# A change to a kernel

A Trainium2 kernel in raw Bass. Each change is traced through the code before it is run; then its result is given, and at the end why.

## The inputs

From the reference program:

~~~python
kernel_name = 'mk_prb_d1_jaxref_r8_6c5516'
~~~

The reference program's inputs, by name, type and shape:

~~~text
L0_attn_hidden_states: float32 [4, 1024, 128]
L0_attn_Wq: float32 [128, 128]
L0_attn_bq: float32 [128]
L0_attn_Wk: float32 [32, 128]
L0_attn_bk: float32 [32]
L0_attn_Wv: float32 [32, 128]
L0_attn_bv: float32 [32]
L0_attn_Wo: float32 [128, 128]
L0_attn_bo: float32 [128]
L0_ffn_w_gate: int32 [384, 128]
L0_ffn_w_up: int32 [384, 128]
L0_ffn_w_down: int32 [128, 384]
~~~

## The kernel

This version passes the check below. Parts that the changes do not touch are left out, as marked.

~~~python
from contextlib import ExitStack
import concourse.bass as bass
from concourse import mybir
F32 = mybir.dt.float32
BF16 = mybir.dt.bfloat16
I32 = mybir.dt.int32
ALU = mybir.AluOpType
ACT = mybir.ActivationFunctionType
AX = mybir.AxisListType
B, T, D = 4, 1024, 128
H, G = 16, 4
HD = D // H
KV = H // G
HID = 384
P = 128
W = 512
NT = T // P
NTT = B * NT
NG = B * KV
PARTS = 3
TERMS = ((0, 3), (24, 2), (40, 1))
MAX_ROW = 48
SCORE_ROW = MAX_ROW + PARTS
E_ROWS = 64
PAIRS = G // 2
NH = T // W
HT = NT // NH
STEPS = NH * NT
SLOTS = 2
HU = G * HT * 2
AU = NH * HU
PER = AU // STEPS
LEAD = 48
S_BANKS = 3
RING = 4
FIRST_RING = 3
SG = G * STEPS
CH = T * B // NG
CT = CH // P
FC = HID // P
VC = 32
SCALE = HD ** -0.5
DEQUANT = 1.0 / 127.0
EPS = 1e-5
C_S0, C_Q, C_K = 0, 2 * D, 4 * D
C_V = C_K + 2 * 32
C_O = C_V + 32
C_ALL = C_O + D
B_S0, B_S1, B_Q, B_V = 0, 2, 4, 6
Q_ROWS = P - HD * KV
PROJECTED = (1, 0, 2, 3)
assert len(PROJECTED) == B
PE_XN, PE_S1, PE_V, PE_VT, PE_Q = (3, 5, 7, 9), (11, 13, 15, 17), (19, 21), (23, 24), tuple(range(26, 42, 2))
NEG_BEHIND = HU + 5
MAX, UP, DOWN, NEG_T, CTX, STAGE, PROJ = "max", "up", "down", "neg_T", "ctx", "stage", "proj"
JOB_AT = {1: (UP, 0), 3: (UP, 1), 5: (NEG_T, 1), 7: (UP, 2), 8: (CTX, 0), 10: (DOWN, 0), 13: (NEG_T, 0), 16: (CTX, 1)}
OUT_AT = (4, 5, 6, 7, 8, 9, 12)
OUTS = 2 * B
def step_order(s, last_group):
    if last_group:
        units = [(MAX, PER * s + LEAD + i) for i in range(PER) if PER * s + LEAD < AU]
        jobs = [JOB_AT[s]] if s in JOB_AT and JOB_AT[s] != (NEG_T, 0) else []
        jobs += [(PROJ, OUT_AT.index(s - 1))] if s - 1 in OUT_AT else []
        jobs += [(STAGE, OUT_AT.index(s))] if s in OUT_AT else []
    else:
        units = [(MAX, PER * s + LEAD + i) for i in range(PER)]
        jobs = [JOB_AT[s]] if s in JOB_AT else []
    return units[:3] + jobs + units[3:]
ORDER = [o for s in range(1, STEPS + 1) for o in step_order(s, False)]
LAST_ORDER = [o for s in range(1, STEPS) for o in step_order(s, True)]
LAST_ORDER += [JOB_AT[STEPS], (STAGE, OUTS - 1), (PROJ, OUTS - 1)]
assert len(ORDER) % RING == 0
def unit(a):
    h, r = divmod(a, AU // NH)
    return h, (1, 0, 3, 2)[r % G], r // (2 * G), r // G % 2
def score_bank(u):
    return u % S_BANKS if u < SG - 1 else 1
def score_before(u):
    return max(v for v in range(-SG, u) if score_bank(v % SG) == score_bank(u))
def attention_swiglu(nc, x, wf, wi, biases, bo, tables, identity, out):
    q_parts = nc.dram_tensor("q_parts", (NG, G, PARTS, HD, T), BF16, kind="Internal").ap()
    k_parts = nc.dram_tensor("k_parts", (NG, PARTS, HD, T), BF16, kind="Internal").ap()
    with ExitStack() as ctx:
        def sb(name, shape, dt=F32):
            return ctx.enter_context(nc.sbuf_tensor(name, shape, dt))
        def sem(name):
            return ctx.enter_context(nc.semaphore(name))
        def sems(name, n=2):
            return [sem(f"{name}{i}") for i in range(n)]
        ident = sb("ident", [P, P])
        ident16 = sb("ident16", [P, P], BF16)
# ... lines 92 to 94 left out
        bias_sb = sb("bias_sb", [P, B_V + 1])
        bo_sb = sb("bo_sb", [P, D])
        rope = sb("rope", [P, 2, T])
        y_all = sb("y_all", [P, NTT, D])
        xn_T = sb("xn_T", [P, B * T])
        ctx_all = sb("ctx_all", [P, NT, NG, G * HD])
        v_all = sb("v_all", [P, NT, NG, HD])
        v_grp = [sb(f"v_grp{i}", [P, NT, VC]) for i in range(2)]
        qa = [sb(f"qa{i}", [P, PAIRS, T], BF16) for i in range(2)]
        ka = [sb(f"ka{i}", [P, T], BF16) for i in range(2)]
        qc = [sb(f"qc{i}", [P, NH, PAIRS, W], BF16) for i in range(2)]
        kc = [sb(f"kc{i}", [P, T], BF16) for i in range(2)]
        probs = sb("probs", [P, SLOTS, G, W])
        acc_sb = sb("acc_sb", [P, NH, W])
        mx = sb("mx", [P, NH, G * HT, 2])
        row_max = sb("row_max", [P, G * HT])
        rest = sb("rest", [P, G * HT])
        neg_max = sb("neg_max", [P, 2 * 2, PARTS, PAIRS * HT], BF16)
        neg_max_T = sb("neg_max_T", [PARTS * G * HT, P], BF16)
        th = sb("th", [P, FC, CH])
        gated = sb("gated", [P, FC, CH])
        hid = sb("hid", [P, FC, CH])
        rec = sb("rec", [P, NH, HT, G])
        stats = sb("stats", [P, NTT, 6])
        mv = sb("mv", [P, NTT, 2])
        ve = sb("ve", [P, NTT])
        sd = sb("sd", [P, NTT])
        rc = sb("rc", [P, NTT])
        nw = sb("nw", [P, NTT])
        rstd = sb("rstd", [P, NTT])
        shift = sb("shift", [P, NTT])
        xn = sb("xn", [P, B, NT, D])
        t1, t2 = (probs[:, 0, 2 * i:2 * i + 2, :].rearrange("p a c -> p (a c)") for i in range(2))
# ... lines 128 to 135 left out
        acc_ps = ctx.enter_context(nc.psum_tensor("acc_ps", [P, W], F32))
        banks = ctx.enter_context(nc.psum_tensor("banks", [P, S_BANKS + RING, W], F32))
        s_ps = banks[:, 0:4, :].rearrange("p (n h) w -> p n h w", n=2)
        xnt_banks = (banks[:, 0, :], acc_ps[:, :])
        def bank(slot):
            return banks[:, S_BANKS + (slot + PER) % RING, :]
        def first_bank(slot):
            return banks[:, 4 + (slot - LEAD - 1) % FIRST_RING, :]
        def first_slot(a):
            return a + (a > NEG_BEHIND)
        x_in = sems("x_in", B)
# ... lines 147 to 149 left out
        ones_set = sem("ones_set")
# ... lines 151 to 171 left out
        q_stored = sem("q_stored")
        k_stored = sems("k_stored")
        q_stored_too = sems("q_stored_too")
        vt_ps = sem("vt_ps")
        vt_done = sem("vt_done")
        v_ps = sem("v_ps")
        v_done = sem("v_done")
        w_done = sem("w_done")
        id_done = sem("id_done")
        bo_added = sem("bo_added")
        qa_loaded = sems("qa_loaded")
        qc_loaded = sems("qc_loaded")
        v_grp_done = sem("v_grp_done")
        a_ready = sem("a_ready")
        max_done = sem("max_done")
        neg_step = sem("neg_step")
        neg_T_ps = sem("neg_T_ps")
        neg_T_done = sem("neg_T_done")
        neg_loaded = sem("neg_loaded")
        scores_ready = sem("scores_ready")
        exp_done = sem("exp_done")
        pv_done = sem("pv_done")
        acc_copied = sem("acc_copied")
        ffn_up = sem("ffn_up")
        tanh_done = sem("tanh_done")
        gated_done = sem("gated_done")
        hid_done = sem("hid_done")
        ffn_down = sem("ffn_down")
        y_done = sem("y_done")
        ctx_ps = sem("ctx_ps")
        rec_done = sem("rec_done")
        normed = sem("normed")
        ctx_T_ps = sem("ctx_T_ps")
        ctx_T_done = sem("ctx_T_done")
        o_ps = sem("o_ps")
        o_done = sem("o_done")
        out_stored = sem("out_stored")
        NEG = 5
        NEG_ROWS = PARTS * PAIRS * HT
        Q_STEPS = 7
        DMAS = 16 * 2 * 2 * PARTS
        DMAS_C = 16 * 2 * (NH + 1) * PARTS
        block = ctx.enter_context(nc.Block())
        def context_half(g, h):
            return ctx_all[:, h * HT:(h + 1) * HT, g, :].rearrange("p t (j d) -> p t j d", j=G)
        def normalise(eng, ops, b, done, halves=1):
            for t in range(NT):
                n = b * NT + t
                last = ops.tensor_scalar(xn[:, b, t, :], y_all[:, n, :], rstd[:, n:n + 1], shift[:, n:n + 1],
                                         ALU.mult, ALU.add)
                if (t + 1) % (NT // halves) == 0:
                    last.then_inc(done, 1)
        HALF = [slice(h * W, (h + 1) * W) for h in range(2)]
        @block.sync
        def _(sp):
# ... lines 227 to 229 left out
            def load_k(g, k_buf, loaded):
                for e in range(2):
                    for c, (row, n) in enumerate(TERMS):
                        sp.dma_start(k_buf[e * E_ROWS + row:e * E_ROWS + row + n * HD, :],
                                     k_parts[g, c, :, :].unsqueeze(0).to_broadcast([n, HD, T])).then_inc(loaded, 16)
            def load_q(g, q_buf, loaded):
                for e in range(2):
                    heads = q_parts[g].rearrange("(a e) n d t -> e (n d) a t", e=2)[e]
                    for row, n in TERMS:
                        rows = slice(e * E_ROWS + row, e * E_ROWS + row + n * HD)
                        q_rows = heads[0:n * HD, :, :]
                        if q_buf in qa:
                            sp.dma_start(q_buf[rows, :, :], q_rows).then_inc(loaded, 16)
                        else:
                            for h in range(NH):
                                sp.dma_start(q_buf[rows, h, :, :],
                                             q_rows[:, :, h * W:(h + 1) * W]).then_inc(loaded, 16)
            def load_parts(g, q_buf, k_buf, loaded):
                load_k(g, k_buf, loaded)
                load_q(g, q_buf, loaded)
            def load_neg(g, h, par):
                sp.wait_ge(neg_T_done, NH * g + h + 1)
                for e in range(2):
                    rows = qc[par][e * E_ROWS + MAX_ROW:e * E_ROWS + SCORE_ROW, h, :, :]
                    sp.dma_start(rows.rearrange("n a c -> n (a c)"),
                                 neg_max_T[e * NEG_ROWS:(e + 1) * NEG_ROWS, :]).then_inc(neg_loaded, 16)
# ... lines 256 to 258 left out
            for n in range(PARTS):
                sp.dma_start(q_parts[0:KV - 1, :, n, :, :].rearrange("g j d t -> (g j) d t"),
                             part[0:Q_ROWS, 0, n, :]).then_inc(q_stored_too[0], 16)
            sp.wait_ge(ones_set, 4)
            sp.wait_ge(k_stored[0], 16 * PARTS)
            load_k(0, ka[0], qa_loaded[0])
# ... lines 265 to 269 left out
            for n in range(PARTS):
                sp.dma_start(k_parts[KV:NG, n, :, :], part[P - Q_ROWS:P, 1, n, :]).then_inc(k_stored[1], 16)
            for n in range(PARTS):
                sp.dma_start(q_parts[KV - 1, :, n, :, :], part[0:P - Q_ROWS, 1, n, :]).then_inc(q_stored_too[1], 16)
            sp.wait_ge(k_stored[1], 16 * PARTS)
            sp.wait_ge(q_stored_too[1], 16 * PARTS)
            load_parts(1, qa[1], ka[1], qa_loaded[1])
            def group(g, par, left):
                if left > 1:
                    sp.wait_ge(pv_done, STEPS * g + SLOTS)
                    load_parts(g + 1, qc[1 - par], kc[1 - par], qc_loaded[1 - par])
                load_neg(g, 1, par)
                if left > 2:
                    sp.wait_ge(a_ready, AU * (g + 1))
                    load_parts(g + 2, qa[par], ka[par], qa_loaded[par])
                if left > 1:
                    load_neg(g + 1, 0, 1 - par)
            with sp.Fori(0, NG // 2 - 1) as pair:
                group(pair * 2, 0, 3)
                group(pair * 2 + 1, 1, 3)
            group(NG - 2, 0, 2)
            group(NG - 1, 1, 1)
            for u in range(OUTS):
                sp.wait_ge(o_done, u + 1)
                sp.dma_start(out[u // 2, (u % 2) * W:(u % 2 + 1) * W, :].rearrange("(t p) d -> p t d", p=P),
                             y_all[:, u * HT:(u + 1) * HT, :]).then_inc(out_stored, 16)
            sp.wait_ge(out_stored, 16 * OUTS)
        @block.gpsimd
        def _(pool):
            for i in range(2):
                for e in range(2):
                    nc.gpsimd.memset(kc[i][e * E_ROWS + 32:(e + 1) * E_ROWS, :], 1.0).then_inc(ones_set, 1)
            pool.wait_ge(ones_set, 4)
            pool.sem_inc(q_stored, 1)
            for b, n in ((1, 2), (2, 3)):
                pool.wait_ge(rstd_done, n)
                normalise(pool, nc.gpsimd, b, xn_done_pool)
            def split_later(i):
                slot, n = (i + 1) % 2, Q_STEPS * i
                rows, twin = (raw[i][:, k, :] for k in range(2))
                pool.wait_ge(raw_done, 2 * PROJECTED.index(i) + 2)
                nc.gpsimd.tensor_tensor(rows, rows, rope[:, 0, :], ALU.mult).then_inc(q_step, 1)
                nc.gpsimd.tensor_tensor(twin, twin, rope[:, 1, :], ALU.mult).then_inc(q_step, 1)
                pool.wait_ge(q_step, n + 2)
                nc.gpsimd.tensor_tensor(rows, rows, twin, ALU.add).then_inc(q_step, 1)
                if i in (1, 2):
                    pool.wait_ge(k_stored[i - 1], 16 * PARTS)
                    pool.wait_ge(q_stored_too[i - 1], 16 * PARTS)
                pool.wait_ge(q_step, n + 3)
                nc.gpsimd.tensor_copy(part[:, slot, 0, :], rows).then_inc(q_step, 1)
                pool.wait_ge(q_step, n + 4)
                nc.gpsimd.tensor_tensor(twin, rows, part[:, slot, 0, :], ALU.subtract).then_inc(q_step, 1)
                pool.wait_ge(q_step, n + 5)
                nc.gpsimd.tensor_copy(part[:, slot, 1, :], twin).then_inc(q_step, 1)
                pool.wait_ge(q_step, n + 6)
                nc.gpsimd.tensor_tensor(part[:, slot, 2, :], twin, part[:, slot, 1, :],
                                        ALU.subtract).then_inc(q_step, 1)
                pool.wait_ge(q_step, n + 7)
            pool.wait_ge(const_in, 48)
            split_later(0)
            def copy_v(g, par):
                nc.gpsimd.tensor_copy(v_grp[par][:, :, 0:HD], v_all[:, :, g, :]).then_inc(v_grp_done, 1)
            pool.wait_ge(ones_done, 2)
            pool.wait_ge(v_done, 1)
            copy_v(0, 0)
            copy_v(1, 1)
            pool.wait_ge(xn_done, 2)
            pool.wait_ge(xn_done_act, 1)
            for b in range(B):
                nc.gpsimd.tensor_tensor(y_all[:, b * NT:(b + 1) * NT, :], y_all[:, b * NT:(b + 1) * NT, :],
                                        bo_sb[:, :].unsqueeze(1).to_broadcast([P, NT, D]),
                                        ALU.add).then_inc(bo_added, 1)
            for b in range(1, B):
                split_later(b)
                for n in range(PARTS):
                    pool.dma_start(q_parts[b * KV:(b + 1) * KV, :, n, :, :].rearrange("g j d t -> (g j) d t"),
                                   part[:, (b + 1) % 2, n, :]).then_inc(q_dma, 16)
                pool.wait_ge(q_dma, 16 * PARTS * b)
                pool.sem_inc(q_stored, 2)
            def group(g, par):
                pool.wait_ge(pv_done, STEPS * (g + 1) + SLOTS)
                copy_v(g + 2, par)
            with pool.Fori(0, NG // 2 - 1) as pair:
                group(pair * 2, 0)
                group(pair * 2 + 1, 1)
        @block.scalar
        def _(act):
            act.dma_start(ident[:, :], identity).then_inc(w_in, 16)
            act.dma_start(wf_sb[:, :], wf).then_inc(w_in, 16)
            act.dma_start(bias_sb[:, :], biases).then_inc(const_in, 16)
            act.dma_start(rope[:, :, :], tables).then_inc(const_in, 16)
            act.dma_start(bo_sb[:, :], bo.partition_broadcast(P)).then_inc(const_in, 16)
            act.dma_start(wi_sb[:, :], wi).then_inc(ffn_in, 16)
            act.sem_inc(exp_done, G)
            def root(tiles, n):
                act.wait_ge(stat, n)
                nc.scalar.activation(sd[:, tiles], ve[:, tiles], ACT.Sqrt).then_inc(sd_done, 1)
            def copy_xn_T(b):
                for h in range(2):
                    act.wait_ge(xnt_ps, 2 * b + h + 1)
                    nc.scalar.activation(xn_T[:, b * T + h * W:b * T + (h + 1) * W], xnt_banks[h],
                                         ACT.Copy).then_inc(xnt_done, 1)
            def split_high(h):
                act.wait_ge(rope_sum, h + 1)
                nc.scalar.activation(part[:, 0, 0, HALF[h]], rot[:, HALF[h]], ACT.Copy).then_inc(part_hi, 1)
            def split_mid(h):
                act.wait_ge(part_res, h + 1)
                nc.scalar.activation(part[:, 0, 1, HALF[h]], res[:, HALF[h]], ACT.Copy).then_inc(part_mid, 1)
            def copy_later(i, n):
                col = (B_Q if i else B_S1) + n
                act.wait_ge(q_ps, 2 * PROJECTED.index(i) + n + 1)
                nc.scalar.activation(raw[i][:, n, :], s_ps[:, n, :, :].rearrange("p a c -> p (a c)"), ACT.Identity,
                                     bias=bias_sb[:, col:col + 1]).then_inc(raw_done, 1)
            def copy_neg(g, h, ps):
                act.wait_ge(neg_T_ps, NH * g + h + 1)
                nc.scalar.activation(neg_max_T[:, :], ps.bitcast(BF16)[0:PARTS * G * HT, 0:P],
                                     ACT.Copy).then_inc(neg_T_done, 1)
            def exps(g, s, heads):
                for j in heads:
                    if j == 0:
                        act.wait_ge(pv_done, STEPS * g + s + 1)
                    act.wait_ge(scores_ready, SG * g + G * s + j + 1)
                    nc.scalar.activation(probs[:, s % SLOTS, j, :], banks[:, score_bank(G * s + j), :], ACT.Exp,
                                         scale=SCALE).then_inc(exp_done, 1)
            root(slice(0, NT), 2 * NT + 1)
            copy_xn_T(0)
            root(slice(NT, 2 * NT), 4 * NT + 2)
            split_high(0)
            split_high(1)
            split_mid(0)
            split_mid(1)
            copy_xn_T(1)
# ... lines 402 to 407 left out
            for t in range(NT):
                n = (B - 1) * NT + t
                last = nc.scalar.activation(xn[:, B - 1, t, :], y_all[:, n, :], ACT.Identity,
                                            bias=shift[:, n:n + 1], scale=rstd[:, n:n + 1])
            last.then_inc(xn_done_act, 1)
            for b in range(2, B):
# ... lines 414 to 419 left out
            act.wait_ge(v_ps, 1)
            nc.scalar.activation(v_all[:, :, :, :], s_ps[:, 1, :, :], ACT.Copy).then_inc(v_done, 1)
            for i in PROJECTED[2:]:
                for n in range(2):
# ... lines 424 to 427 left out
            exps(0, 0, range(G))
            def group(g, left):
                slot = 0
                for s in range(1, STEPS + (left > 1)):
                    after = (g + (s + 1) // STEPS, (s + 1) % STEPS)
                    more = s + 1 < STEPS or left > 1
                    if more:
                        exps(*after, range(G - 1))
                    for kind, n in step_order(s, left == 1):
                        if kind == UP:
                            act.wait_ge(ffn_up, FC * g + n + 1)
                            nc.scalar.activation(th[:, n, :], bank(slot)[:, 0:CH], ACT.Tanh,
                                                 scale=0.5).then_inc(tanh_done, 1)
                        if kind == NEG_T:
                            copy_neg(g + 1 - n, n, bank(slot))
                        slot += 1
                    if more:
                        exps(*after, [G - 1])
                    if s % NT == NT - 1:
                        act.wait_ge(pv_done, STEPS * g + s + 1 + SLOTS)
                        nc.scalar.activation(acc_sb[:, s // NT, :], acc_ps[:, :], ACT.Copy).then_inc(acc_copied, 1)
            act.wait_ge(q_step, Q_STEPS)
            exps(0, 1, range(G))
            with act.Fori(0, NG // 2 - 1) as pair:
                group(pair * 2, 3)
                group(pair * 2 + 1, 3)
            group(NG - 2, 2)
            group(NG - 1, 1)
        @block.vector
        def _(dve):
            dve.sem_inc(normed, 1)
            dve.sem_inc(acc_copied, 1)
            for i in range(2):
                nc.vector.memset(v_grp[i][:, :, :], 0.0)
            nc.vector.memset(neg_max[:, :, :, :], 0.0)
            dve.drain()
            for i in range(2):
                nc.vector.memset(v_grp[i][:, :, HD:HD + 1], 1.0).then_inc(ones_done, 1)
            def moments(b, before):
                dve.wait_ge(x_in[b], 16)
                for n in range(b * NT, (b + 1) * NT):
                    nc.vector.bn_stats(stats[:, n, :], y_all[:, n, :]).then_inc(stat, 1)
                dve.wait_ge(stat, before + NT)
                for n in range(b * NT, (b + 1) * NT):
                    nc.vector.bn_aggr(mv[:, n, :], stats[:, n, :]).then_inc(stat, 1)
            def add_eps(tiles, before):
                dve.wait_ge(stat, before)
                nc.vector.tensor_scalar(ve[:, tiles], mv[:, tiles, 1], EPS, None, ALU.add).then_inc(stat, 1)
            def root(tiles, i):
                n = 5 * i
                dve.wait_ge(sd_done, i + 1)
                nc.vector.reciprocal(rc[:, tiles], sd[:, tiles]).then_inc(newton, 1)
                dve.wait_ge(newton, n + 1)
                nc.vector.tensor_tensor(nw[:, tiles], ve[:, tiles], rc[:, tiles], ALU.mult).then_inc(newton, 1)
                dve.wait_ge(newton, n + 2)
                nc.vector.tensor_tensor(nw[:, tiles], nw[:, tiles], rc[:, tiles], ALU.mult).then_inc(newton, 1)
                dve.wait_ge(newton, n + 3)
                nc.vector.tensor_scalar(nw[:, tiles], nw[:, tiles], -0.5, 1.5, ALU.mult, ALU.add).then_inc(newton, 1)
                dve.wait_ge(newton, n + 4)
                nc.vector.tensor_tensor(rstd[:, tiles], nw[:, tiles], rc[:, tiles], ALU.mult).then_inc(newton, 1)
                dve.wait_ge(newton, n + 5)
                nc.vector.scalar_tensor_tensor(shift[:, tiles], mv[:, tiles, 0], -1.0, rstd[:, tiles], ALU.mult,
                                               ALU.mult).then_inc(rstd_done, 1)
            def rotate(h, n):
                dve.wait_ge(proj_ps, 2 * h + n + 1)
                nc.vector.scalar_tensor_tensor((t1, t2)[n][:, HALF[h]], s_ps[:, n, h, :],
                                               bias_sb[:, B_S0 + n:B_S0 + n + 1], rope[:, n, HALF[h]], ALU.add,
                                               ALU.mult).then_inc(rope_mul, 1)
            moments(0, 0)
            add_eps(slice(0, NT), 2 * NT)
# ... lines 498 to 504 left out
            for h in range(2):
                rotate(h, 0)
                rotate(h, 1)
                dve.wait_ge(rope_mul, 2 * (h + 1))
                nc.vector.tensor_tensor(rot[:, HALF[h]], t1[:, HALF[h]], t2[:, HALF[h]], ALU.add)\
                    .then_inc(rope_sum, 1)
            for h in range(2):
                dve.wait_ge(rope_sum, h + 1)
                dve.wait_ge(part_hi, h + 1)
                nc.vector.tensor_tensor(res[:, HALF[h]], rot[:, HALF[h]], part[:, 0, 0, HALF[h]],
                                        ALU.subtract).then_inc(part_res, 1)
            for h in range(2):
                dve.wait_ge(part_res, h + 1)
                dve.wait_ge(part_mid, h + 1)
                nc.vector.tensor_tensor(part[:, 0, 2, HALF[h]], res[:, HALF[h]], part[:, 0, 1, HALF[h]],
                                        ALU.subtract).then_inc(part_lo, 1)
            for b in range(2, B):
                moments(b, 2 * b * NT + 2)
            add_eps(slice(2 * NT, NTT), 2 * NTT + 2)
            root(slice(2 * NT, NTT), 2)
            nc.vector.tensor_copy(ident16[:, :], ident[:, :]).then_inc(id_done, 1)
            dve.wait_ge(ffn_in, 16)
            nc.vector.tensor_scalar(w_ffn[:, :], wi_sb[:, :], DEQUANT, None, ALU.mult).then_inc(w_done, 1)
            def reduce_max(g, a, ps):
                dve.wait_ge(a_ready, AU * g + a + 1)
                h, j, t, k = unit(a % AU)
                col = (j % 2 * PAIRS + j // 2) * HT + t
                nc.vector.tensor_reduce(out=mx[:, h, col, k:k + 1], in_=ps, op=ALU.max,
                                        axis=AX.X).then_inc(max_done, 1)
            def by_e(tile):
                return tile[:, :].rearrange("p (e c) -> p e c", e=2)
            def split_neg(g, h, step):
                n = NEG * (NH * g + h)
                if step == 0:
                    dve.wait_ge(max_done, HU * (NH * g + h + 1))
                    made = nc.vector.tensor_tensor(row_max[:, :], mx[:, h, :, 0], mx[:, h, :, 1], ALU.max)
                else:
                    dve.wait_ge(neg_step, n + step)
                if step == 1:
                    made = nc.vector.tensor_scalar(neg_max[:, 0:2, 0, :], by_e(row_max), -1.0, None, ALU.mult)
                elif step == 2:
                    made = nc.vector.scalar_tensor_tensor(by_e(rest), by_e(row_max), -1.0, neg_max[:, 0:2, 0, :],
                                                          ALU.mult, ALU.subtract)
                elif step == 3:
                    made = nc.vector.tensor_copy(neg_max[:, 0:2, 1, :], by_e(rest))
                elif step == 4:
                    made = nc.vector.tensor_tensor(neg_max[:, 0:2, 2, :], by_e(rest), neg_max[:, 0:2, 1, :], ALU.subtract)
                made.then_inc(neg_step, 1)
            def maximum(g, a, ps, last_unit=False):
                reduce_max(g, a, ps)
                done, step = divmod(a + 1, HU)
                if done and step < NEG:
                    half = done - 1
                    for i in range(step, NEG if last_unit else step + 1):
                        split_neg(g + half // NH, half % NH, i)
            for a in range(LEAD):
                maximum(0, a, first_bank(first_slot(a)))
            def hidden(g, c, ps):
                dve.wait_ge(tanh_done, FC * g + c + 1)
                nc.vector.scalar_tensor_tensor(gated[:, c, :], th[:, c, :], 1.0, ps[:, 0:CH], ALU.add,
                                               ALU.mult).then_inc(gated_done, 1)
                dve.wait_ge(gated_done, FC * g + c + 1)
                nc.vector.scalar_tensor_tensor(hid[:, c, :], gated[:, c, :], 0.5, ps[:, CH:2 * CH],
                                               ALU.mult, ALU.mult).then_inc(hid_done, 1)
            def add_ffn(g, ps):
                dve.wait_ge(bo_added, B)
                dve.wait_ge(ffn_down, g + 1)
                chunk = y_all[:, bass.ds(g * CT, CT), :]
                nc.vector.tensor_tensor(chunk, chunk, ps[:, 0:CT * D].rearrange("p (t d) -> p t d", t=CT),
                                        ALU.add).then_inc(y_done, 1)
            def normalise_context(g, h, ps):
                ps = ps.rearrange("p (t j c) -> p t j c", t=HT, j=G)
                dve.wait_ge(ctx_ps, NH * g + h + 1)
                nc.vector.reciprocal(rec[:, h, :, :], ps[:, :, :, HD]).then_inc(rec_done, 1)
                dve.wait_ge(rec_done, NH * g + h + 1)
                nc.vector.tensor_tensor(context_half(g, h), ps[:, :, :, 0:HD],
                                        rec[:, h, :, :].unsqueeze(3).to_broadcast([P, HT, G, HD]),
                                        ALU.mult).then_inc(normed, 1)
            def copy_ctx_T(u, ps):
                dve.wait_ge(ctx_T_ps, u + 1)
                nc.vector.tensor_copy(ctx_T[:, (u % 2) * W:(u % 2 + 1) * W], ps).then_inc(ctx_T_done, 1)
            def add_attention(u, ps):
                dve.wait_ge(o_ps, u + 1)
                piece = y_all[:, u * HT:(u + 1) * HT, :]
                nc.vector.tensor_tensor(piece, piece, ps.rearrange("p (t d) -> p t d", d=D),
                                        ALU.add).then_inc(o_done, 1)
            def job(g, slot, kind, n):
                ps = bank(slot)
                if kind == UP:
                    hidden(g, n, ps)
                elif kind == DOWN:
                    add_ffn(g, ps)
                elif kind == CTX:
                    normalise_context(g, n, ps)
                elif kind == STAGE:
                    copy_ctx_T(n, ps)
                elif kind == PROJ:
                    add_attention(n, ps)
            def group(g, order):
                for slot, (kind, n) in enumerate(order):
                    if kind == MAX:
                        maximum(g, n, bank(slot), last_unit=order is LAST_ORDER and n == AU - 1)
                    else:
                        job(g, slot, kind, n)
            for i in range(PER):
                maximum(0, LEAD + i, bank(i - PER))
            with dve.Fori(0, NG // 2 - 1) as pair:
                group(pair * 2, ORDER)
                group(pair * 2 + 1, ORDER)
            group(NG - 2, ORDER)
            group(NG - 1, LAST_ORDER)
        @block.tensor
        def _(pe):
            pe.sem_inc(pv_done, SLOTS)
            pe.wait_ge(w_in, 32)
            def transpose_xn(b, h):
                if b == 0:
                    pe.wait_ge(xn_done, h + 1)
                elif b == B - 1:
                    pe.wait_ge(xn_done_act, 1)
                else:
                    pe.wait_ge(xn_done_pool, b)
                if b == 1 and h == 0:
                    pe.wait_ge(rope_mul, 1)
                if b >= 1:
                    pe.wait_ge(xnt_done, 2 * b + h - 1)
                if b == 2 and h == 0:
                    pe.wait_ge(raw_done, 1)
                for t in range(HT):
                    last = nc.tensor.transpose(xnt_banks[h][:, t * P:(t + 1) * P], xn[:, b, h * HT + t, :],
                                               ident[:, :])
                last.then_inc(xnt_ps, 1)
            def project(c, b, n, h):
                return nc.tensor.matmul(s_ps[:, n, h, :], wf_sb[:, c + n * D:c + (n + 1) * D],
                                        xn_T[:, b * T + h * W:b * T + (h + 1) * W], start=True, stop=True)
            def project_tiles(n, h, columns):
                for b, c in enumerate(columns):
                    last = nc.tensor.matmul(s_ps[32 * b:32 * b + 32, n, h, :], wf_sb[:, c:c + 32],
                                            xn_T[:, b * T + h * W:b * T + (h + 1) * W], start=True, stop=True)
                return last
# ... lines 645 to 658 left out
            def max_unit(par, a, ps):
                h, j, t, k = unit(a)
                t += h * HT
                rows = slice(j % 2 * E_ROWS, j % 2 * E_ROWS + MAX_ROW)
                nc.tensor.matmul(ps, qa[par][rows, j // 2, t * P:(t + 1) * P],
                                 ka[par][rows, k * W:(k + 1) * W], start=True, stop=True).then_inc(a_ready, 1)
            def transpose_neg(g, h, ps):
                pe.wait_ge(neg_step, NEG * (NH * g + h + 1))
                nc.tensor.transpose(ps.bitcast(BF16)[0:4 * NEG_ROWS, 0:P],
                                    neg_max[:, :, :, :].rearrange("p e n c -> p (e n c)"), ident16[:, :])\
                    .then_inc(neg_T_ps, 1)
            def scores(g, par, s, j):
                kt, h = s % NT, s // NT
                u = G * s + j
                if kt == 0 and j == 0:
                    pe.wait_ge(neg_loaded, (NH * g + h + 1) * 2 * 16)
                pe.wait_ge(exp_done, SG * g + score_before(u) + 1 + G)
                rows = slice(j % 2 * E_ROWS, j % 2 * E_ROWS + SCORE_ROW)
                nc.tensor.matmul(banks[:, score_bank(u), :], kc[par][rows, kt * P:(kt + 1) * P],
                                 qc[par][rows, h, j // 2, :], start=True, stop=True).then_inc(scores_ready, 1)
            pe.wait_ge(qa_loaded[0], DMAS)
            for a in range(LEAD):
                if a >= FIRST_RING:
                    pe.wait_ge(max_done, a + 1 - FIRST_RING + (NEG_BEHIND < a <= NEG_BEHIND + FIRST_RING))
                if a == NEG_BEHIND + FIRST_RING:
                    pe.wait_ge(neg_T_done, 1)
                max_unit(0, a, first_bank(first_slot(a)))
                if a in PE_XN:
# ... lines 687 to 722 left out
                if a == NEG_BEHIND:
                    pe.wait_ge(id_done, 1)
                    pe.wait_ge(max_done, a - 1)
                    transpose_neg(0, 0, first_bank(NEG_BEHIND + 1))
            pe.wait_ge(raw_done, 2 * B)
# ... lines 728 to 731 left out
            def weigh(g, par, s):
                kt, h = s % NT, s // NT
                if s == 0:
                    pe.wait_ge(v_grp_done, g + 1)
                if kt == 0:
                    pe.wait_ge(acc_copied, NH * g + h + 1)
                pe.wait_ge(exp_done, SG * g + G * (s + 1) + G)
                for j in range(G):
                    last = nc.tensor.matmul(acc_ps[VC * j:VC * (j + 1), :], v_grp[par][:, kt, :],
                                            probs[:, s % SLOTS, j, :], start=(kt == 0), stop=(kt == NT - 1))
                last.then_inc(pv_done, 1)
            def ffn_gate_up(g, c, ps):
                for n in range(2):
                    last = nc.tensor.matmul(ps[:, n * CH:(n + 1) * CH],
                                            w_ffn[:, n * HID + c * P:n * HID + (c + 1) * P],
                                            xn_T[:, bass.ds(g * CH, CH)], start=True, stop=True)
                last.then_inc(ffn_up, 1)
            def ffn_down_proj(g, ps):
                pe.wait_ge(hid_done, FC * (g + 1))
                for t in range(CT):
                    for c in range(FC):
                        last = nc.tensor.matmul(ps[:, t * D:(t + 1) * D], hid[:, c, t * P:(t + 1) * P],
                                                w_ffn[:, 2 * HID + c * D:2 * HID + (c + 1) * D],
                                                start=(c == 0), stop=(c == FC - 1))
                last.then_inc(ffn_down, 1)
            def transpose_context(g, h, ps):
                pe.wait_ge(acc_copied, NH * g + h + 2)
                for t in range(HT):
                    last = nc.tensor.transpose(ps[:, t * P:(t + 1) * P], acc_sb[:, h, t * P:(t + 1) * P],
                                               ident[:, :])
                last.then_inc(ctx_ps, 1)
            def transpose_stage(u, ps):
                b, h = u // 2, u % 2
                pe.wait_ge(normed, NH * (KV * b + KV - 1) + h + 2)
                for t in range(HT):
                    last = nc.tensor.transpose(ps[:, t * P:(t + 1) * P],
                                               ctx_all[:, h * HT + t, b * KV:(b + 1) * KV, :]
                                               .rearrange("p g c -> p (g c)"), ident[:, :])
                last.then_inc(ctx_T_ps, 1)
            def project_out(u, ps):
                pe.wait_ge(ctx_T_done, u + 1)
                for t in range(HT):
                    c = (u % 2) * W + t * P
                    last = nc.tensor.matmul(ps[:, t * D:(t + 1) * D], ctx_T[:, c:c + P], wf_sb[:, C_O:C_O + D],
                                            start=True, stop=True)
                last.then_inc(o_ps, 1)
            def bank_left(g, kind, n, back=0):
                if kind == MAX:
                    pe.wait_ge(max_done, AU * g + n + 1 - AU * back)
                elif kind == UP:
                    pe.wait_ge(hid_done, FC * g + n + 1 - FC * back)
                elif kind == DOWN:
                    pe.wait_ge(y_done, g + 1 - back)
                elif kind == NEG_T:
                    pe.wait_ge(neg_T_done, NH * g + NH * (1 - n) + n + 1 - NH * back)
                elif kind == CTX:
                    pe.wait_ge(normed, NH * g + n + 2 - NH * back)
                elif kind == STAGE:
                    pe.wait_ge(ctx_T_done, n + 1)
                elif kind == PROJ:
                    pe.wait_ge(o_done, n + 1)
            def take(g, par, slot, order):
                if slot >= RING:
                    bank_left(g, *order[slot - RING])
# ... lines 796 to 811 left out
                elif kind == PROJ:
                    project_out(n, ps)
            def next_scores(g, pair, par, s, j):
                s += 1
                if s == STEPS and j == 0:
                    if par == 0:
                        pe.wait_ge(qc_loaded[1], (pair + 1) * DMAS_C)
                    else:
                        pe.wait_ge(qc_loaded[0], (pair + 2) * DMAS_C)
                scores(g + s // STEPS, par if s < STEPS else 1 - par, s % STEPS, j)
            def group(g, pair, par, left):
                order = LAST_ORDER if left == 1 else ORDER
                slot = 0
                for s in range(1, STEPS + (left > 1)):
                    if PER * s + LEAD == AU and left > 1:
                        if par == 0:
                            pe.wait_ge(qa_loaded[1], (pair + 1) * DMAS)
                        else:
                            pe.wait_ge(qa_loaded[0], (pair + 2) * DMAS)
                    if PER * (s + 1) + LEAD == AU and left > 2:
                        pe.wait_ge(q_stored, pair + 1)
                    todo = step_order(s, left == 1)
                    units = [o for o in todo if o[0] == MAX]
                    more = s + 1 < STEPS or left > 1
                    jobs_at = G - 1 if units else G - 2
                    for j in range(G):
                        if j == jobs_at:
                            for _ in range(len(todo) - len(units)):
                                take(g, par, slot, order)
                                slot += 1
                        if j == G - 1:
                            weigh(g + s // STEPS, par if s < STEPS else 1 - par, s % STEPS)
                        if units:
                            take(g, par, slot, order)
                            slot += 1
                        if more:
                            next_scores(g, pair, par, s, j)
                for slot in range(slot, len(order)):
                    take(g, par, slot, order)
            for i in range(PER):
                if i > 0:
                    pe.wait_ge(max_done, LEAD + i - FIRST_RING)
                if i == PER - 1:
                    weigh(0, 0, 0)
# ... lines 856 to 862 left out
_INS = ["x", "wf", "wi", "biases", "bo", "tables", "identity"]
def kernel(**inputs):
# ... lines 865 to 869 left out
    half = [1, 3, 5, 7, 0, 2, 4, 6]
# ... lines 871 to 880 left out
    biases = np.stack([np.concatenate([q[:Q_ROWS], k]) for q, k in zip(b_q, b_k)]
                      + [np.concatenate([q[Q_ROWS:]] + [k] * (B - 1)) for q, k in zip(b_q, b_k)]
                      + b_q + [np.tile(bv, B)], axis=1)
    freq = (np.float32(1.0) / np.float32(10000.0) ** (np.arange(0, HD, 2, dtype=np.float32) / np.float32(HD)))
    angle = np.arange(T, dtype=np.float32)[None, :] * freq.astype(np.float32)[:, None]
    cos = np.tile(np.cos(angle), (P // len(freq), 1))
    sin = np.tile(np.concatenate([-np.sin(angle), np.sin(angle)], axis=0), (P // HD, 1))
# ... lines 888 to 894 left out
    aps = [nc.dram_tensor(n, v.shape, mybir.dt.from_np(v.dtype), kind="ExternalInput").ap() for n, v in arrays.items()]
    out = nc.dram_tensor("out_0", (B, T, D), F32, kind="ExternalOutput").ap()
# ... lines 897 to 900 left out
~~~

## The check

Each version is built for the chip and then run in the instruction-level simulator with its race detector on. The run must end, and the outputs must be finite and agree with the reference within bounds. A version can fail by a data race, a semaphore race, a deadlock, NaN or inf, wrong values, a read of memory that it has not written, or a refusal by the build. The simulator fills memory that was never written with NaN and refuses most reads of bytes that still belong to an earlier tile.

## Change 1, to the kernel above

~~~diff
--- before.py
+++ after.py
@@ -107,8 +107,9 @@
         probs = sb("probs", [P, SLOTS, G, W])
         acc_sb = sb("acc_sb", [P, NH, W])
         mx = sb("mx", [P, NH, G * HT, 2])
-        row_max = sb("row_max", [P, G * HT])
+        row_max = sb("row_max", [P, NH, G * HT])
         rest = sb("rest", [P, G * HT])
+        nought = sb("nought", [P, G * HT])
         neg_max = sb("neg_max", [P, 2 * 2, PARTS, PAIRS * HT], BF16)
         neg_max_T = sb("neg_max_T", [PARTS * G * HT, P], BF16)
         th = sb("th", [P, FC, CH])
@@ -184,6 +185,7 @@
         v_grp_done = sem("v_grp_done")
         a_ready = sem("a_ready")
         max_done = sem("max_done")
+        row_done = sem("row_done")
         neg_step = sem("neg_step")
         neg_T_ps = sem("neg_T_ps")
         neg_T_done = sem("neg_T_done")
@@ -206,7 +208,7 @@
         o_ps = sem("o_ps")
         o_done = sem("o_done")
         out_stored = sem("out_stored")
-        NEG = 5
+        NEG = 4
         NEG_ROWS = PARTS * PAIRS * HT
         Q_STEPS = 7
         DMAS = 16 * 2 * 2 * PARTS
@@ -325,6 +327,24 @@
                 nc.gpsimd.tensor_tensor(part[:, slot, 2, :], twin, part[:, slot, 1, :],
                                         ALU.subtract).then_inc(q_step, 1)
                 pool.wait_ge(q_step, n + 7)
+            def by_e(tile):
+                return tile.rearrange("p (e c) -> p e c", e=2)
+            def split_max(g, h):
+                n = NEG * (NH * g + h)
+                rows = by_e(row_max[:, h, :])
+                pool.wait_ge(row_done, NH * g + h + 1)
+                pool.wait_ge(neg_T_ps, NH * g + h)
+                nc.gpsimd.tensor_tensor(neg_max[:, 0:2, 0, :], rows, by_e(nought[:, :]), ALU.add)\
+                    .then_inc(neg_step, 1)
+                pool.wait_ge(neg_step, n + 1)
+                nc.gpsimd.tensor_tensor(by_e(rest[:, :]), rows, neg_max[:, 0:2, 0, :], ALU.subtract)\
+                    .then_inc(neg_step, 1)
+                pool.wait_ge(neg_step, n + 2)
+                nc.gpsimd.tensor_tensor(neg_max[:, 0:2, 1, :], by_e(rest[:, :]), by_e(nought[:, :]), ALU.add)\
+                    .then_inc(neg_step, 1)
+                pool.wait_ge(neg_step, n + 3)
+                nc.gpsimd.tensor_tensor(neg_max[:, 0:2, 2, :], by_e(rest[:, :]), neg_max[:, 0:2, 1, :],
+                                        ALU.subtract).then_inc(neg_step, 1)
             pool.wait_ge(const_in, 48)
             split_later(0)
             def copy_v(g, par):
@@ -339,7 +359,7 @@
                 nc.gpsimd.tensor_tensor(y_all[:, b * NT:(b + 1) * NT, :], y_all[:, b * NT:(b + 1) * NT, :],
                                         bo_sb[:, :].unsqueeze(1).to_broadcast([P, NT, D]),
                                         ALU.add).then_inc(bo_added, 1)
-            for b in range(1, B):
+            def later(b):
                 split_later(b)
                 for n in range(PARTS):
                     pool.dma_start(q_parts[b * KV:(b + 1) * KV, :, n, :, :].rearrange("g j d t -> (g j) d t"),
@@ -347,11 +367,33 @@
                 pool.wait_ge(q_dma, 16 * PARTS * b)
                 pool.sem_inc(q_stored, 2)
             def group(g, par):
+                split_max(g, 1)
+                split_max(g + 1, 0)
                 pool.wait_ge(pv_done, STEPS * (g + 1) + SLOTS)
                 copy_v(g + 2, par)
-            with pool.Fori(0, NG // 2 - 1) as pair:
-                group(pair * 2, 0)
-                group(pair * 2 + 1, 1)
+            split_max(0, 1)
+            later(1)
+            split_max(1, 0)
+            pool.wait_ge(pv_done, STEPS + SLOTS)
+            copy_v(2, 0)
+            split_max(1, 1)
+            later(2)
+            split_max(2, 0)
+            pool.wait_ge(pv_done, STEPS * 2 + SLOTS)
+            copy_v(3, 1)
+            split_max(2, 1)
+            later(3)
+            split_max(3, 0)
+            pool.wait_ge(pv_done, STEPS * 3 + SLOTS)
+            copy_v(4, 0)
+            group(3, 1)
+            with pool.Fori(0, NG // 2 - 3) as pair:
+                group(pair * 2 + 4, 0)
+                group(pair * 2 + 5, 1)
+            for g in (NG - 2, NG - 1):
+                split_max(g, 1)
+                if g + 1 < NG:
+                    split_max(g + 1, 0)
         @block.scalar
         def _(act):
             act.dma_start(ident[:, :], identity).then_inc(w_in, 16)
@@ -383,7 +425,7 @@
             def copy_neg(g, h, ps):
                 act.wait_ge(neg_T_ps, NH * g + h + 1)
                 nc.scalar.activation(neg_max_T[:, :], ps.bitcast(BF16)[0:PARTS * G * HT, 0:P],
-                                     ACT.Copy).then_inc(neg_T_done, 1)
+                                     ACT.Copy, scale=-1.0).then_inc(neg_T_done, 1)
             def exps(g, s, heads):
                 for j in heads:
                     if j == 0:
@@ -460,6 +502,7 @@
             for i in range(2):
                 nc.vector.memset(v_grp[i][:, :, :], 0.0)
             nc.vector.memset(neg_max[:, :, :, :], 0.0)
+            nc.vector.memset(nought[:, :], 0.0)
             dve.drain()
             for i in range(2):
                 nc.vector.memset(v_grp[i][:, :, HD:HD + 1], 1.0).then_inc(ones_done, 1)
@@ -531,34 +574,39 @@
                 col = (j % 2 * PAIRS + j // 2) * HT + t
                 nc.vector.tensor_reduce(out=mx[:, h, col, k:k + 1], in_=ps, op=ALU.max,
                                         axis=AX.X).then_inc(max_done, 1)
-            def by_e(tile):
-                return tile[:, :].rearrange("p (e c) -> p e c", e=2)
-            def split_neg(g, h, step):
-                n = NEG * (NH * g + h)
+            def max_rows(g, h):
+                dve.wait_ge(max_done, HU * (NH * g + h + 1))
+                nc.vector.tensor_tensor(row_max[:, h, :], mx[:, h, :, 0], mx[:, h, :, 1],
+                                        ALU.max).then_inc(row_done, 1)
+            def maximum(g, a, ps):
+                reduce_max(g, a, ps)
+                if (a + 1) % HU == 0:
+                    half = (a + 1) // HU - 1
+                    dve.wait_ge(neg_step, NEG * (NH * g + half - 1))
+                    max_rows(g + half // NH, half % NH)
+            def split_first(step):
+                rows = row_max[:, 0, :].rearrange("p (e c) -> p e c", e=2)
+                left = rest[:, :].rearrange("p (e c) -> p e c", e=2)
+                dve.wait_ge(row_done, 1)
+                if step > 0:
+                    dve.wait_ge(neg_step, step)
                 if step == 0:
-                    dve.wait_ge(max_done, HU * (NH * g + h + 1))
-                    made = nc.vector.tensor_tensor(row_max[:, :], mx[:, h, :, 0], mx[:, h, :, 1], ALU.max)
+                    made = nc.vector.tensor_copy(neg_max[:, 0:2, 0, :], rows)
+                elif step == 1:
+                    made = nc.vector.tensor_tensor(left, rows, neg_max[:, 0:2, 0, :], ALU.subtract)
+                elif step == 2:
+                    made = nc.vector.tensor_copy(neg_max[:, 0:2, 1, :], left)
                 else:
-                    dve.wait_ge(neg_step, n + step)
-                if step == 1:
-                    made = nc.vector.tensor_scalar(neg_max[:, 0:2, 0, :], by_e(row_max), -1.0, None, ALU.mult)
-                elif step == 2:
-                    made = nc.vector.scalar_tensor_tensor(by_e(rest), by_e(row_max), -1.0, neg_max[:, 0:2, 0, :],
-                                                          ALU.mult, ALU.subtract)
-                elif step == 3:
-                    made = nc.vector.tensor_copy(neg_max[:, 0:2, 1, :], by_e(rest))
-                elif step == 4:
-                    made = nc.vector.tensor_tensor(neg_max[:, 0:2, 2, :], by_e(rest), neg_max[:, 0:2, 1, :], ALU.subtract)
+                    made = nc.vector.tensor_tensor(neg_max[:, 0:2, 2, :], left, neg_max[:, 0:2, 1, :], ALU.subtract)
                 made.then_inc(neg_step, 1)
-            def maximum(g, a, ps, last_unit=False):
-                reduce_max(g, a, ps)
-                done, step = divmod(a + 1, HU)
-                if done and step < NEG:
-                    half = done - 1
-                    for i in range(step, NEG if last_unit else step + 1):
-                        split_neg(g + half // NH, half % NH, i)
             for a in range(LEAD):
-                maximum(0, a, first_bank(first_slot(a)))
+                if a == HU - 1:
+                    reduce_max(0, a, first_bank(first_slot(a)))
+                    max_rows(0, 0)
+                else:
+                    reduce_max(0, a, first_bank(first_slot(a)))
+                    if 0 <= a - HU < NEG:
+                        split_first(a - HU)
             def hidden(g, c, ps):
                 dve.wait_ge(tanh_done, FC * g + c + 1)
                 nc.vector.scalar_tensor_tensor(gated[:, c, :], th[:, c, :], 1.0, ps[:, 0:CH], ALU.add,
@@ -603,7 +651,7 @@
             def group(g, order):
                 for slot, (kind, n) in enumerate(order):
                     if kind == MAX:
-                        maximum(g, n, bank(slot), last_unit=order is LAST_ORDER and n == AU - 1)
+                        maximum(g, n, bank(slot))
                     else:
                         job(g, slot, kind, n)
             for i in range(PER):
~~~

### Trace

1. The hunks in order.
 - Buffers: `row_max` becomes `[P, NH, G * HT]` = [128, 2, 16]; `nought` [128, 16] fp32 is new.
 - Semaphore `row_done` is new; `NEG` goes from 5 to 4, which touches the counts of `neg_step`.
 - Pool gains `by_e` and `split_max`, which touch `row_max`, `rest`, `nought`, `neg_max`, `neg_step`, `row_done` and `neg_T_ps`.
 - Pool's `later(b)` work is interleaved with `split_max` and `copy_v`; the loop shrinks to `NG // 2 - 3`.
 - ACT `copy_neg` gains `scale=-1.0`.
 - DVE clears `nought`; `split_neg` gives way to `max_rows`, a new `maximum`, and `split_first`; `last_unit` goes.

2. Numbers: NG = 16, HU = 32, AU = 64, PER = 4, LEAD = 48, STEPS = 16. Index idx = 2g + h numbers the halves. Per half, `neg_step` rises by 4, and PE waits `NEG * (NH * g + h + 1)` = 4(idx + 1). `NEG` is read in `transpose_neg`, `split_max`, `maximum` and DVE's lead loop, all with the new value.

3. Lead phase on DVE. At a = 31, `reduce_max` raises `max_done` to 32, then `max_rows(0, 0)` waits for 32 and raises `row_done` to 1. At a = 32 to 35, `split_first(0..3)` runs after each reduction, with `dve.wait_ge(neg_step, step)` between dependent steps, ending at `neg_step` 4. PE at a = 37 has issued units 0 to 37, waits `max_done` 36, then `neg_step` 4. Does DVE need unit 38 to get there? The fourth split follows the reduction of a = 35, already issued, so no cycle exists. The destination is slot 38, whose bank was last used by slot 35; `max_done` 36 covers its reduction.

4. Who writes `neg_step`? DVE makes increments 1 to 4, Pool the rest. Can Pool's first increment meet an early wait? `split_max(0, 1)` waits `neg_T_ps` >= 1, which PE raises only after passing `neg_step` >= 4. DVE's own waits for 1 to 3 precede that too. The two writers are therefore strictly ordered.

5. Pool inside one split: operation 1 writes part 0, then waits n + 1; operation 2 writes `rest`, waits n + 2; operation 3 writes part 1, waits n + 3; operation 4 reads `rest` and part 1. Every read of a Pool result has its semaphore wait. The next split rewrites `rest` only after `neg_step` n + 5, hence after operation 4's n + 4.

6. Overwriting `neg_max` while PE transposes it: split idx waits `neg_T_ps` >= idx, so transposes 0 to idx - 1 are complete. The unused blocks 2:4 still hold the memset zeros.

7. Overwriting `row_max` while Pool reads it. `maximum` computes half = (a + 1)/32 - 1 and waits `NEG * (NH * g + half - 1)`.
 - g = 0, a = 63: half 1, wait 0, writes row 1 for the first time.
 - g = 0, a = 95: half 2, wait 4, so split (0, 0) has read row 0; writes idx 2.
 - g = 1, a = 63: wait 8, so split (0, 1) has read row 1.
 - g = 15, a = 63: wait 120, splits 0 to 29; idx 31 overwrites idx 29's row.
 In general splits up to idx - 2 are complete, exactly the previous reader of that row. Pool's read follows `row_done` >= idx + 1, incremented only by DVE.

8. `mx`: the old step 1 waited for step 0 at once; the new `max_rows` has no DVE wait on `row_done`. Is a later `reduce_max` able to overwrite `mx[:, h]` under that read? The next write to the same h comes after 32 reductions of the other half. `max_rows(idx + 1)` in between waits `max_done` for all of those, and they lie behind `max_rows(idx)` in DVE's queue. The Trainium skill, "VectorE: DVE Perf Modes", has the next operation start only once the pipe empties, with visibility of writes as the exception; here the `max_done` wait of `max_rows(idx + 1)` stands between the earlier read and the later write. The hazard closes.

9. `nought`: cleared on DVE before `dve.drain()`; Pool waits `ones_done` >= 2, incremented after the drain, before its first use. It is written by that name over the full [128, 16].

10. Coverage on Pool: splits (0,1), (1,0), (1,1), (2,0), (2,1), (3,0); then `group(3, 1)` gives (3,1), (4,0); the loop with 5 trips has g = 4 to 13, giving (4,1) to (14,0); the tail gives (14,1), (15,0), (15,1). With (0,0) on DVE that is all 32, in order. `copy_v` runs for 2, 3, 4, then 5, then 6 to 15, with parity g % 2 each time; the last index is 4 * 2 + 5 + 2 = 15.

11. Can Pool block PE in a cycle? Group g on PE needs split (g, 1) at s = 5 and (g + 1, 0) at s = 13. DVE produces a = 63 at s = 3 and a = 95 at s = 11. Before (g, 1), for g = 1 to 14, Pool waits `pv_done` for all of group g - 1, complete at s = 15 of that group. `weigh(g + 1, ..., 0)` at s = 16 wants `v_grp_done` g + 2, and `copy_v(g + 1)` precedes split (g, 1). The DVE wait at a = 95 wants split (g, 1), which needs only the s = 3 row and an older transpose. No cycle appears.

12. `later(b)` now delays split (b, 0). Its waits are `raw_done`, `k_stored`, `q_stored_too`, `q_step` and `q_dma`; the printed SP stores feeding `k_stored` and `q_stored_too` come before SP's group loop. `q_stored` starts at 1 and becomes 3, 5, 7. PE in pair 1 wants 2 at g = 2; `later(1)` precedes split (1, 0). Pair 3 wants 4 at g = 6 and pair 5 wants 6 at g = 10; both are satisfied earlier. `raw` is declared among omitted lines, so any alias of it cannot be read here. The printed gates on it are still in place.

13. Pool preamble: could split (0, 1) wait behind something PE has not reached? Before it stand the memsets, `normalise`, `split_later(0)`, `copy_v`, and the `bo_added` additions, whose waits (`v_done`, `xn_done`, `xn_done_act` among them) belong to set-up that precedes PE's groups. The wait at s = 5 is met.

14. Values. The parts now hold +max as hi + mid + lo in bf16, with residuals subtracted in fp32; adding `nought` rounds like a copy. `copy_neg` multiplies by -1 during the PSUM read. The Trainium skill, "ScalarE: Activation LUTs", gives `func(scale * in + bias)`, and changing a sign is exact. So `neg_max_T` holds the negated parts as before. The first half on DVE also uses the positive sign, so both producers agree with the new scale.

15. Operand legality. Pool touches only SBUF: `rows`, `nought`, `rest` and `neg_max`, all [128, 2, 8] views starting at partition 0. fp32 and bf16 mixing matches operands already used in `split_later`. DVE's `split_first` is likewise SBUF only. The space growth is 128 bytes per partition. `by_e` and `split_neg` leave DVE, and no printed DVE line still calls them; `maximum` has no remaining caller passing `last_unit`.

16. Forecast: the riskiest new access is DVE's rewrite of `row_max` under Pool's read, closed by `dve.wait_ge(neg_step, NEG * (NH * g + half - 1))`. The remaining uncertainty is the omitted aliasing of `raw` and the detector's view of step 8. No failure follows from the printed lines, so a pass is expected.

Verdict before the run: it passes the check (chance of passing: 82 in 100).

### Result

The version passed the check. It also gave the right result on a Trainium2 chip.

## Why change 1 passed

A near version failed with a data race:

~~~text
RaceCondition: Serialization hazard (Pool instruction with Q7 core 0 writing SBUF partitions 32-47 then Pool instruction with Q7 core 2 writing SBUF partitions 32-47): the earlier instruction is Pool instruction #7 and engine Pool is only synchronized with Pool instructions through #4 when the current instruction issues; two Q7 cores both reading, or both writing, the same 16 SBUF partitions at the same time can corrupt data and hang the Pool engine (seen on trn2 hardware). Make the Pool engine wait for the earlier instruction's completion before it issues the current one.
Earlier instruction:
[cut]
~~~

From that version to this one:

~~~diff
--- before.py
+++ after.py
@@ -302,6 +302,5 @@
                 for e in range(2):
                     nc.gpsimd.memset(kc[i][e * E_ROWS + 32:(e + 1) * E_ROWS, :], 1.0).then_inc(ones_set, 1)
-            nc.gpsimd.memset(nought[:, :], 0.0).then_inc(ones_set, 1)
-            pool.wait_ge(ones_set, 5)
+            pool.wait_ge(ones_set, 4)
             pool.sem_inc(q_stored, 1)
             for b, n in ((1, 2), (2, 3)):
@@ -504,4 +503,5 @@
                 nc.vector.memset(v_grp[i][:, :, :], 0.0)
             nc.vector.memset(neg_max[:, :, :, :], 0.0)
+            nc.vector.memset(nought[:, :], 0.0)
             dve.drain()
             for i in range(2):
~~~

The risky place is where `nought` is first cleared. The near version did it on Pool, directly behind four memsets of `kc[i][e * E_ROWS + 32:(e + 1) * E_ROWS, :]`, with the wait only afterwards (`pool.wait_ge(ones_set, 5)`).

A Pool compute instruction counts its Q7 cores from the operand's start partition. With `e` = 0 the `kc` memset starts at partition 32, so core 0 writes 32-47. `nought[:, :]` starts at 0, so core 2 writes 32-47. The message names exactly these cores and partitions. The pair is likely an `e` = 0 `kc` memset followed by the `nought` memset, since the instruction text is cut. The buffers differ; the deciding rule, from the message, concerns the partitions.

In the passing version `nc.vector.memset(nought[:, :], 0.0)` is on DVE, and `pool.wait_ge(ones_set, 4)` completes all four `kc` memsets before any full-height Pool instruction. The two buffers `kc` use the same cores on the same partitions, and `e` = 1 puts the same cores on other partitions, so those four do not conflict.

DVE's clear reaches Pool through `dve.drain()`, the `ones_done` increments and `pool.wait_ge(ones_done, 2)`. Inside `split_max` all operands start at partition 0, and the `neg_step` waits order the steps.

The trace in hindsight. The forecast was right. Step 9 closed the visibility of `nought`, and steps 5 to 7 the shared tiles, but no step compared Q7 core maps between the `kc` memsets and full-height Pool work.

Step 8 is false in "the old step 1 waited for step 0 at once": outside the `last_unit` case, another `reduce_max` ran in between. It also says "the next operation start only once the pipe empties"; the Trainium skill's Vector page says one that is not held starts earlier.

Step 11 is false in "The DVE wait at a = 95 wants split (g, 1)": the value is 4(2g + 1), which ends with split (g, 0).

Step 12 rested on left-out lines for `raw`; the pass shows no fault there in the simulator or the chip run.

To carry over. When a Pool instruction is added beside Pool instructions whose operands start at another partition, work out which Q7 core takes each block of 16 partitions, and look for a completion wait between them even when the buffers differ.
